# A change to a kernel

A Trainium2 kernel in raw Bass for eight cores. Each change is traced through the code before it is run; then its result is given, and at the end why.

## The inputs

From the reference program:

~~~python
kernel_name = 'mk_conv_seq_d4_conv_nchw512_r2_236206'
~~~

The reference program's inputs, by name, type and shape, before any split over the cores:

~~~text
x: float32 [8, 256, 32, 32]
L0_conv_gn_w: float32 [256]
L0_conv_gn_b: float32 [256]
L0_conv_wq: float32 [256, 256]
L0_conv_bq: float32 [256]
L0_conv_wk: float32 [256, 256]
L0_conv_bk: float32 [256]
L0_conv_wv: float32 [256, 256]
L0_conv_bv: float32 [256]
L0_conv_wp: float32 [256, 256]
L0_conv_bp: float32 [256]
L1_conv_gn_gamma: float32 [256]
L1_conv_gn_beta: float32 [256]
L1_conv_wq: float32 [256, 256]
L1_conv_bq: float32 [256]
L1_conv_wk: float32 [256, 256]
L1_conv_bk: float32 [256]
L1_conv_wv: float32 [256, 256]
L1_conv_bv: float32 [256]
L1_conv_wp: float32 [256, 256]
L1_conv_bp: float32 [256]
L2_conv_Wq: float32 [32, 256]
L2_conv_bq: float32 [32]
L2_conv_Wk: float32 [32, 256]
L2_conv_bk: float32 [32]
L2_conv_Wv: float32 [256, 256]
L2_conv_bv: float32 [256]
L2_conv_gamma: float32 [1]
L3_conv_w_proj: float32 [256, 768]
L3_conv_b_proj: float32 [768]
L3_conv_w_out: float32 [256, 256]
L3_conv_b_out: float32 [256]
~~~

## The kernel

This version passes the check below. Parts that the changes do not touch are left out, as marked.

~~~python
from contextlib import ExitStack
import concourse.bass as bass
from concourse import mybir
F32 = mybir.dt.float32
F32R = mybir.dt.float32r
ALU = mybir.AluOpType
ACT = mybir.ActivationFunctionType
AX_X = mybir.AxisListType.X
CORES = 8
P = 128
C = 256
CT = C // P
N = 1024
NT = N // P
CH = 512
NCH = N // CH
TCH = CH // P
GROUPS = 32
GN_EPS = 1e-6
D = 32
H = 8
HG = P // D
NG = H // HG
ST = 3 * D
SCALE_C = float(C) ** -0.5
SCALE_D = float(D) ** -0.5
DMA = 16
VW = C + 2
BLK = NG * NCH
STEPS3 = BLK * NT
RING3 = 3
PB3 = 5
PAIRS = HG * TCH
SINGLES = NCH * PAIRS
STEP_MAX = SINGLES // NT
LEAD = 4
MAX_FIRST = 4
PV_BANK, DEN_BANK, MAX_BANK = 3, 4, 5
MAX_BANKS = 3
# ... lines 40 to 47 stand in the diff
LAG = (2, 2, 3)
EARLY2 = {5: ((0, range(0, 3)),), 6: ((0, range(3, 6)),), 7: ((0, range(6, 8)), (1, range(0, 8)))}
SMALL = {}
for _l in range(2):
    for _name in ("gn_w", "gn_b", "bq", "bk", "bv", "bp"):
        SMALL[_l, _name] = (len(SMALL) * CT, CT)
_at = len(SMALL) * CT
for _key, _width in (((2, "bv"), CT), ((2, "gamma"), 1), ((2, "bq"), 1), ((2, "bk"), 1), ((3, "b"), 3 * NG), ((3, "b_out"), CT)):
# ... lines 56 to 58 left out
def build(nc, x, consts, small_dram, w_gn, w2, w3, out):
    ctx = ExitStack()
    with ctx:
# ... lines 62 to 67 left out
        banks = ctx.enter_context(nc.psum_tensor("banks", [P, 8, CH], F32))
        xa = sb("xa", [P, CT, N])
        h = sb("h", [P, CT, N])
        h_hi, h_lo = sb("h_hi", [P, CT, N], F32R), sb("h_lo", [P, CT, N], F32R)
# ... lines 72 to 93 left out
        w_qkv3 = [sb(f"w_qkv3_{s}", [P, 3, CT, C], F32R) for s in ("hi", "lo")]
# ... lines 95 to 97 left out
        ident, gmean = ident_mean[:, 0, :], ident_mean[:, 1, :]
        dev_mean = sb("dev_mean", [P, P])
# ... lines 100 to 103 left out
        t_b = sb("t_b", [P, 2])
        out_b = sb("out_b", [P, CT])
        def col(l, name):
            at, width = SMALL[l, name]
# ... lines 108 to 119 left out
        qk3 = [[(split_at[4 * g + 2 * part], split_at[4 * g + 2 * part + 1]) for part in range(2)] for g in range(NG)]
# ... lines 121 to 133 left out
        consts_loaded, small_loaded, x_loaded = sem("consts_loaded"), sem("small_loaded"), sems("x_loaded", CT)
        wqk_loaded, wvp_loaded, w2_loaded, w3_loaded, out_w_loaded = sems("wqk_loaded", 2), sems("wvp_loaded", 2), sem("w2_loaded"), sem("w3_loaded"), sem("out_w_loaded")
        ones_set, set_for_pool, bq_wide_set = sem("ones_set"), sem("set_for_pool"), sem("bq_wide_set")
        uw_made, vw_made, u_bias_made = (sems(n, 2) for n in ("uw_made", "vw_made", "u_bias_made"))
        uw_hi_done, uw_lo_done, vw_hi_done, vw_lo_done = (sems(n, 2) for n in ("uw_hi_done", "uw_lo_done", "vw_hi_done", "vw_lo_done"))
        u_bias_done, o_bias_made, o_bias_done = (sems(n, 2) for n in ("u_bias_done", "o_bias_made", "o_bias_done"))
        out_b_made, out_b_done = sem("out_b_made"), sem("out_b_done")
        gamma_done, ob2_done = sem("gamma_done"), sem("ob2_done")
        w2_hi, w2_lo, w3_hi, w3_lo = sem("w2_hi"), sem("w2_lo"), sem("w3_hi"), sem("w3_lo")
        chain = sem("chain")
        stats_made = sem("stats_made")
        dev_mean_set, bk_placed, t_bias_made = sem("dev_mean_set"), sem("bk_placed"), sem("t_bias_made")
# ... lines 146 to 149 left out
        hi_done, lo_done = sems("hi_done", 4), sems("lo_done", 4)
# ... lines 151 to 154 left out
        acc_made, x_new = sems("acc_made", 3), sems("x_new", 3)
        unit_made, unit_hi, unit_full, unit_lo = sem("unit_made"), sem("unit_hi"), sem("unit_full"), sem("unit_lo")
        stacked, pool_stacked, ones_placed = sems("stacked", len(STACKS)), sem("pool_stacked"), sem("ones_placed")
        first_made, first_done = sem("first_made"), sem("first_done")
        max3_made, max3_done, head_max_made, rows_made, rows_done = (sem(n) for n in ("max3_made", "max3_done", "head_max_made", "rows_made", "rows_done"))
        rows_placed = sems("rows_placed", BLK)
# ... lines 161 to 163 left out
        def tile(t):
            return slice(t * P, (t + 1) * P)
        def chunk(ch):
            return slice(ch * CH, (ch + 1) * CH)
        def pair(first):
            return banks[:, first:first + 2, :].rearrange("p a n -> p (a n)")
        def value_banks(j2):
            return 4 + 2 * (j2 % 2)
        def turned_half(part, it, half):
            return turned[:, it // TCH, part, half * TCH:(half + 1) * TCH, tile(it % TCH)]
        def turn_bank(half):
            return banks[:, 4 + half, :].rearrange("p (j n) -> p j n", n=P)
        def halves_turned(it, half):
            return NCH * it + half + 1
# ... lines 178 to 195 stand in the diff
            return probs3[PB3 - 1][:, k % HG, :]
        def stack_of(kind, g, ch):
            n = [k == kind and of == g and ch in chunks for k, of, chunks in STACKS].index(True)
            return stacked[n], 3 * DMA * (HG - POOL_HEADS if n == POOL_STACK else HG)
        def unit_index(kind, g, ch):
            return UNITS.index((kind, g, ch))
        RING = []
        for _s in range(STEPS3):
            if _s % NT == ROWS_AT + 1 and _s // NT + 1 < BLK:
                RING.append(("rows", _s // NT + 1, 0))
            RING += [("score", _s, hd) for hd in range(HG)]
        def ring(*use):
            n = RING.index(use)
            return n, banks[:, RING_BANK[n], :]
# ... lines 210 to 223 stand in the diff
            return banks[:, MAX_BANK + 1 + t, :]
        def rows_turned(n):
            return (ring3_full, ring("rows", n, 0)[0] + 1) if n else (rows_made, 1)
        def rows_copied(n):
            return (ring3_free, ring("rows", n, 0)[0] + 1) if n else (rows_done, 1)
        def sum_pairs(s):
            return range((s - SUM_AT) // 2, (s - SUM_AT) // 2 + 1) if s >= SUM_AT and s % 2 == 0 else range(0)
        def stack(eng, n, of_group, done):
            kind, g, chunks = STACKS[n]
            part = "qk".index(kind)
            lo_row, at = (2, 1)[part], slice(chunks[0] * CH, (chunks[-1] + 1) * CH)
            eng.wait_ge(unit_lo, qk_before(unit_index(kind, g, chunks[-1]) + 1))
            for hd in of_group:
                for r in range(3):
                    src = qk3[g][part][r == lo_row][D * hd:D * (hd + 1), at]
                    dst = stacks[g][part][D * r:D * (r + 1), chunks[0]:chunks[-1] + 1, hd, :]
                    src = src.rearrange("p (c n) -> p c n", n=CH)
                    eng.dma_start(dst.bitcast(F32), src.bitcast(F32)).then_inc(done, DMA)
        block = ctx.enter_context(nc.Block())
        @block.sync
        def _(sp):
            for t in range(CT):
                sp.dma_start(xa[:, t, :], x[:, t, :]).then_inc(x_loaded[t], DMA)
            for a in range(2):
                sp.dma_start(raw_qk[0][:, a, :, 0:C], w_gn[0][:, a]).then_inc(wqk_loaded[0], DMA)
            sp.dma_start(raw_vp[0], w_gn[0][:, 2:4]).then_inc(wvp_loaded[0], DMA)
            sp.wait_ge(x_loaded[CT - 1], DMA)
            sp.wait_ge(wqk_loaded[0], 2 * DMA)
            for a in range(2):
                sp.dma_start(raw_qk[1][:, a, :, 0:C], w_gn[1][:, a]).then_inc(wqk_loaded[1], DMA)
            sp.dma_start(raw_vp[1], w_gn[1][:, 2:4]).then_inc(wvp_loaded[1], DMA)
            sp.dma_start(raw2, w2).then_inc(w2_loaded, DMA)
            sp.dma_start(raw3, w3[:, 0:3]).then_inc(w3_loaded, DMA)
            sp.dma_start(out_w[:, :, :], w3[:, 3]).then_inc(out_w_loaded, DMA)
            def place_rows(n):
                sp.wait_ge(*rows_copied(n))
                dst = stacks[n // NCH][0][ST:ST + 1, n % NCH, :, :].rearrange("p h (t q) -> p (h t) q", q=P)
# ... lines 261 to 268 stand in the diff
                place_rows(n)
            for ch in range(NCH):
                for t in range(CT):
                    sp.wait_ge(out_done, CT * ch + t + 1)
                    sp.dma_start(out[:, t, chunk(ch)], xa[:, t, chunk(ch)]).then_inc(stored, DMA)
            sp.wait_ge(stored, DMA * NCH * CT)
        @block.tensor
        def _(pe):
            mm = nc.tensor.matmul
            def mm3(dst, lhs, rhs, first, last):
                for n, (i, j) in enumerate(((0, 0), (0, 1), (1, 0))):
                    ins = mm(dst, lhs[i], rhs[j], start=first and n == 0, stop=last and n == 2)
                return ins
            def halves(both, *at):
                return [b[at] for b in both]
            full = slice(0, P)
            h_both, u_both, v_both = (h_hi, h_lo), (u_hi, u_lo), (v_hi, v_lo)
            def make_u_weights(l):
                pe.wait_ge(wqk_loaded[l], 2 * DMA)
# ... lines 288 to 290 left out
                for t in range(CT):
                    for m in range(CT):
                        ins = mm(banks[:, UW_BANKS[t], 0:VW], wq[l][:, m, tile(t)], wk[l][:, m, :], start=m == 0, stop=m == CT - 1)
                    ins.then_inc(uw_made[l], 1)
            def make_v_weights(l, t):
                if t == 0:
                    pe.wait_ge(wvp_loaded[l], DMA)
                for m in range(CT):
                    ins = mm(banks[:, VW_BANK, t * C:(t + 1) * C], wv[l][:, m, tile(t)], wp[l][:, m, :], start=m == 0, stop=m == CT - 1)
                ins.then_inc(vw_made[l], 1)
            def make_u_bias(l):
                for t in range(CT):
                    for m in range(CT):
                        ins = mm(banks[:, BIAS_BANK, BIAS + t:BIAS + t + 1], wk[l][:, m, tile(t)], col(l, "bq")[:, m:m + 1], start=m == 0, stop=m == CT - 1)
# ... lines 305 to 310 stand in the diff
                ins.then_inc(t_bias_made, 1)
            def make_o_bias(l):
                pe.wait_ge(v_lo_done[l], 4)
                for t in range(CT):
                    for m in range(CT):
                        ins = mm(banks[:, O_BIAS_BANK, t:t + 1], wp[l][:, m, tile(t)], col(l, "bv")[:, m:m + 1], start=m == 0, stop=m == CT - 1)
                ins.then_inc(o_bias_made[l], 1)
            def make_out_bias():
                pe.wait_ge(out_w_loaded, DMA)
                pe.wait_ge(v_lo_done[2], 1)
                for t in range(CT):
                    for g in range(NG):
                        ins = mm(banks[:, VW_BANK, t:t + 1], out_w[:, g, tile(t)], col(3, "b")[:, 2 * NG + g:2 * NG + g + 1], start=g == 0, stop=g == NG - 1)
                ins.then_inc(out_b_made, 1)
            def group_mean(l):
                pe.wait_ge(mv_made[l], CT)
                pe.wait_ge(dev_mean_set, 1)
                mm(banks[:, DMEAN_BANK, 0:CT], dev_mean[:, :], mv[:, :, 0], start=True, stop=True).then_inc(dmean_made, 1)
                mm(banks[:, GMEAN_BANK, 0:CT], gmean, mv[:, :, 0], start=True, stop=True).then_inc(gmean_made, 1)
                mm(banks[:, GVAR_BANK, 0:CT], gmean, mv[:, :, 1], start=True, stop=False)
            def group_variance(l):
                pe.wait_ge(gvar_in, l + 1)
                mm(banks[:, GVAR_BANK, 0:CT], gmean, vv[:, :], start=False, stop=True).then_inc(gvar_made, 1)
            def convolve_u(l, k):
# ... lines 335 to 338 left out
                if l < 2:
                    if k == 3:
                        pe.wait_ge(vw_lo_done[l], 1)
                    for t in range(CT):
                        pe.wait_ge(hi_done[l], CT * ch + t + 1)
                        for i in range(2):
                            mm(banks[:, k, :], u_w[i][:, t, tile(which)], h_hi[:, t, chunk(ch)], start=t == 0 and i == 0, stop=False)
                    for t in range(CT):
                        pe.wait_ge(lo_done[l], CT * ch + t + 1)
                        ins = mm(banks[:, k, :], u_w[0][:, t, tile(which)], h_lo[:, t, chunk(ch)], start=False, stop=t == CT - 1)
                else:
                    for t in range(CT):
                        pe.wait_ge(lo_done[l], CT * ch + t + 1)
                        ins = mm3(banks[0:ST, k, :], halves(qk_w2, full, which, t), halves(h_both, full, t, chunk(ch)), t == 0, t == CT - 1)
                ins.then_inc(u_made[l], 1)
            def convolve_u_first(l):
                parts = [(which, t) for t in range(CT) for which in range(2)]
                for which, t in parts:
                    pe.wait_ge(uw_hi_done[l], t + 1)
                    pe.wait_ge(hi_done[l], t + 1)
# ... lines 359 to 362 left out
                for which, t in parts:
                    pe.wait_ge(lo_done[l], t + 1)
# ... lines 365 to 367 left out
            def convolve_values(l, j2):
# ... lines 369 to 372 left out
                if j2 == 1 and l:
                    pe.wait_ge(x_new[l - 1], CT * NCH)
                if j2 == 1 and l < 2:
                    pe.wait_ge(u_bias_done[l], 1)
# ... lines 377 to 386 left out
            def scores(l, it):
# ... lines 388 to 391 left out
                for half in range(NCH):
                    dst = banks[:, 2 * (it % 2) + half, :]
# ... lines 394 to 399 left out
            def turn(l, it):
                pe.wait_ge(p_done[l], it + 1)
                for half in range(NCH):
                    if it == 0:
                        pe.wait_ge(v_lo_done[l], 3)
                    else:
                        pe.wait_ge(turned_lo[l], halves_turned(it - 1, half))
# ... lines 407 to 409 left out
            def weigh(l, ch, mt, keys, tiles=(0, TCH)):
                at = slice(tiles[0] * P, tiles[1] * P)
                if keys[0] == 0:
                    if ch == 0 and mt == 1 and l < 2:
                        pe.wait_ge(o_bias_done[l], 1)
                    if mt == 0:
                        pe.wait_ge(turned_lo[l], halves_turned(TCH * ch + tiles[1] - 1, NCH - 1))
                    if ch == 0:
                        pe.wait_ge(v_lo_done[l], NT // 2)
                    else:
                        pe.wait_ge(x_new[l], mt + 1)
                for jt in keys:
                    ins = mm3(banks[:, 6 + mt, at], halves(v_both, full, jt, tile(mt)), [turned[:, ch, part, jt, at] for part in range(2)],
                              jt == 0, jt == NT - 1)
                if keys[-1] == NT - 1 and tiles[1] == TCH:
                    ins.then_inc(acc_made[l], 1)
            def attend(l):
                all_keys, early, late = range(NT), range(NT // 2), range(NT // 2, NT)
                if l < 2:
                    convolve_u_first(l)
# ... lines 430 to 435 stand in the diff
                    convolve_values(l, 1)
                else:
                    for k in range(4):
                        convolve_u(l, k)
                    convolve_values(l, 0)
# ... lines 441 to 462 left out
                else:
                    turn(l, NT - 3)
                    weigh(l, 0, 0, early, (2, TCH))
                    turn(l, NT - 2)
                    weigh(l, 0, 0, late, (2, TCH))
                    turn(l, NT - 1)
                    weigh(l, 0, 1, all_keys, (2, TCH))
                if l < 2:
                    weigh(l, 1, 0, all_keys)
                    weigh(l, 1, 1, all_keys)
            def keep_busy(count):
                for _ in range(count):
# ... lines 475 to 485 stand in the diff
            make_u_bias(0)
            attend(0)
            make_u_weights(1)
            group_mean(1)
            group_variance(1)
            for t in range(CT):
                make_v_weights(1, t)
# ... lines 493 to 541 stand in the diff
            def turn_max3(n):
                pe.wait_ge(head_max_made, n + 1)
                if n:
                    pe.wait_ge(ring3_free, ring_before(ring("rows", n, 0)[0]))
                mm(row_bank(n), head_max[:, n, :], ident, start=True, stop=True).then_inc(rows_turned(n)[0], 1)
            def score3(s, hd):
                n = s // NT
# ... lines 549 to 556 stand in the diff
                            pe.wait_ge(*stack_of("k", 0, key_chunk))
                    pe.wait_ge(ones_placed, g + 1)
                    pe.wait_ge(rows_placed[n], DMA)
                use, dst = ring("score", s, hd)
                before = ring_before(use)
                if before:
                    pe.wait_ge(ring3_free, before)
                if use == four_from:
                    pe.wait_ge(max3_done, (BLK - 1) * SINGLES)
                mm(dst, stacks[g][1][0:ST + 1, jt // TCH, hd, tile(jt % TCH)], stacks[g][0][0:ST + 1, ch, hd, :], start=True, stop=True).then_inc(ring3_full, 1)
            def weigh3(s):
                n, jt = s // NT, s % NT
# ... lines 569 to 571 left out
                if jt == 0 and n:
                    pe.wait_ge(pv3_copied, n)
                for hd in range(HG):
                    ins = mm(banks[D * hd:D * (hd + 1), PV_BANK, :], v3[:, jt, (n // NCH * HG + hd) * D:(n // NCH * HG + hd + 1) * D],
                             probs3[s % PB3][:, hd, :], start=jt == 0, stop=jt == NT - 1)
                ins.then_inc(pv3_made, 1)
            def add_denominators(s, first, last):
                for hd in range(HG):
                    ins = mm(banks[D * hd:D * (hd + 1), DEN_BANK, :], ones[:, :], probs3[s % PB3][:, hd, :], start=first, stop=last)
                return ins
# ... lines 582 to 587 stand in the diff
                ins.then_inc(sum3_used, 1)
            def project(ch, t, groups):
                pe.wait_ge(heads_div, groups[-1] * NCH + ch + 1)
                if ch:
                    pe.wait_ge(out_done, t + 1)
                elif t == 0:
                    pe.wait_ge(max3_done, (BLK - 1) * SINGLES)
                for group in groups:
                    ins = mm(proj_bank(t), out_w[:, group, tile(t)], heads[:, group, chunk(ch)], start=group == 0, stop=group == NG - 1)
                if groups[-1] == NG - 1:
                    ins.then_inc(proj_made, 1)
# ... lines 599 to 617 stand in the diff
            for c in range(maxima_before(0)):
                row_max3(c)
            for s in range(STEPS3):
                n, jt = s // NT, s % NT
                maxima = list(maxima_by(s))
                for hd in range(HG):
                    score3(s, hd)
                    for c in maxima[hd:hd + 1]:
                        row_max3(c)
                for c in maxima[HG:]:
                    row_max3(c)
                if s:
                    weigh3(s - 1)
                for k in sum_pairs(s):
# ... lines 632 to 647 stand in the diff
        def _(act):
            run = nc.scalar.activation
            act.dma_start(small[:, :], small_dram).then_inc(small_loaded, DMA)
            act.dma_start(ident_mean[:, :, :], consts).then_inc(consts_loaded, DMA)
            def split_u_weights(l, tiles=range(CT)):
                for t in tiles:
# ... lines 654 to 663 left out
            def normalise(l, ch):
                for t in range(CT):
                    act.wait_ge(norm_made[l], t + 1)
                    run(h_hi[:, t, chunk(ch)], xa[:, t, chunk(ch)], ACT.Identity, bias=gn_t[:, t:t + 1], scale=gn_s[:, t:t + 1]).then_inc(hi_done[l], 1)
            def split_input(l, ch, tiles=range(CT)):
                for t in tiles:
                    act.wait_ge(x_new[l - 1], CT * ch + t + 1)
                    run(h_hi[:, t, chunk(ch)], xa[:, t, chunk(ch)], ACT.Copy).then_inc(hi_done[l], 1)
            def split_u(l, k):
                which, ch = k % 2, k // 2
                act.wait_ge(u_made[l], k + 1)
                if l < 2:
                    if k == 0:
                        act.wait_ge(u_bias_done[l], 1)
                    run(u_hi[:, which, chunk(ch)], banks[:, k, :], ACT.Identity, bias=u_b[:, l, which:which + 1]).then_inc(u_hi_done[l], 1)
                else:
                    run((q2, k2)[which][:, chunk(ch)], banks[0:ST, k, :], ACT.Identity, bias=col(2, ("bq", "bk")[which])[0:ST, :]).then_inc(u_hi_done[l], 1)
            def split_values(l, j2):
                act.wait_ge(v_made[l], j2 + 1)
                first = value_banks(j2)
                run(v_hi[:, 2 * j2:2 * j2 + 2, :], banks[:, first:first + 2, 0:C], ACT.Copy).then_inc(v_hi_done[l], 1)
            def exps(l, it):
                act.wait_ge(bias_set[l], it + 1)
                if it >= PB:
                    act.wait_ge(turn_made[l], halves_turned(it - PB, NCH - 1))
                run(probs[:, it % PB, :], pair(2 * (it % 2)), ACT.Exp, bias=bias[:, it:it + 1], scale=SCALE_C if l < 2 else 1.0,
                    accum_out=den[:, it:it + 1]).then_inc(exp_done[l], 1)
            def split_turned(l, it):
                for half in range(NCH):
                    act.wait_ge(turn_made[l], halves_turned(it, half))
                    run(turned_half(0, it, half), turn_bank(half), ACT.Copy).then_inc(turned_hi[l], 1)
# ... lines 695 to 747 left out
            def unit_high(n):
                kind, g, at = UNITS[n]
# ... lines 750 to 752 left out
                else:
                    part = "qk".index(kind)
                    run(qk3[g][part][0][:, chunk(at)], unit_bank(n), ACT.Identity, bias=col(3, "b")[:, part * NG + g:part * NG + g + 1]).then_inc(unit_hi, 1)
            def unit_entire(n):
                kind, g, at = UNITS[n]
# ... lines 758 to 762 left out
                run(unit_whole(k), unit_bank(n), ACT.Identity, bias=col(3, "b")[:, part * NG + g:part * NG + g + 1]).then_inc(unit_full, 1)
            def copy_rows(n):
                act.wait_ge(*rows_turned(n))
                if n >= 2:
                    act.wait_ge(rows_placed[n - 2], DMA)
                run(max_rows[n % 2], row_bank(n), ACT.Copy, scale=-1.0).then_inc(rows_copied(n)[0], 1)
            def exp3(s):
                if s == PB3 - 1:
                    act.wait_ge(unit_lo, qk_before(len(UNITS)))
                if s >= PB3:
                    before = s - PB3
                    act.wait_ge(pv3_made, before + 1)
                    if before % 2:
                        act.wait_ge(sum3_done, before // 2 + 1)
                    else:
                        act.wait_ge(sum3_used, before // 2 + 1)
                for hd in range(HG):
                    use, src = ring("score", s, hd)
                    act.wait_ge(ring3_full, use + 1)
                    run(probs3[s % PB3][:, hd, :], src, ACT.Exp, scale=SCALE_D).then_inc(ring3_free, 1)
# ... lines 783 to 799 left out
            for s in range(STEPS3):
                n, jt = s // NT, s % NT
                exp3(s)
                if jt == 0 and n:
                    copy_heads(n - 1)
                if jt == ROWS_AT and n + 1 < BLK:
                    copy_rows(n + 1)
        @block.gpsimd
        def _(pool):
            tt = nc.gpsimd.tensor_tensor
            pool.wait_ge(set_for_pool, 1)
# ... lines 811 to 821 stand in the diff
                    tt(rden[:, it:it + 1], den[:, it:it + 1], neg_one[:, :], ALU.pow).then_inc(rden_done[l], 1)
                    pool.wait_ge(rden_done[l], it + 1)
                    tt(probs[:, it % PB, :], probs[:, it % PB, :], rden[:, it:it + 1].to_broadcast([P, N]), ALU.mult).then_inc(p_done[l], 1)
            for l in range(3):
                if l < 2:
                    pool.wait_ge(ve_made, l + 1)
                    tt(rstd[:, :], ve[:, :], neg_half[:, :], ALU.pow).then_inc(rstd_made, 1)
                if l == 0:
                    pool.wait_ge(w2_loaded, DMA)
                    tt(gamma_wv, raw_v2, col(2, "gamma").to_broadcast([P, CT * C]), ALU.mult).then_inc(gamma_done, 1)
# ... lines 832 to 836 left out
            def unit_low(n):
                kind, g, at = UNITS[n]
# ... lines 839 to 841 left out
                pool.wait_ge(unit_full, qk_before(n) + 1)
                tt(lo[:, chunk(at)], unit_whole(qk_before(n)), hi[:, chunk(at)].bitcast(F32), ALU.subtract).then_inc(unit_lo, 1)
# ... lines 844 to 846 left out
            pool.wait_ge(hi_done[3], CT + 1)
            tt(h_lo[:, 0, chunk(1)], xa[:, 0, chunk(1)], h_hi[:, 0, chunk(1)].bitcast(F32), ALU.subtract).then_inc(lo_done[3], 1)
# ... lines 849 to 852 left out
            pool.wait_ge(unit_lo, qk_before(len(UNITS)))
            for g in range(1, NG):
                place_ones(g)
            def sum_pair(k):
# ... lines 857 to 859 left out
                tt(both, both, other, ALU.add).then_inc(sum3_done, 1)
            def divide_heads(n):
                pool.wait_ge(inverted, (DIVIDE_PARTS - 1) * (n + 1))
                pool.wait_ge(pv3_copied, n + 1)
                tt(heads[:, n // NCH, chunk(n % NCH)], heads_raw, rden3[:, :], ALU.mult).then_inc(heads_div, 1)
# ... lines 865 to 869 left out
        def _(dve):
            tt, ts, stt = nc.vector.tensor_tensor, nc.vector.tensor_scalar, nc.vector.scalar_tensor_tensor
# ... lines 872 to 881 left out
            def statistics(ch, tiles=range(CT)):
                for t in tiles:
                    nc.vector.bn_stats(stats[:, t, ch, :], xa[:, t, chunk(ch)]).then_inc(stats_made, 1)
            def normalise(l):
                dve.wait_ge(stats_made, (l + 1) * CT * NCH)
# ... lines 887 to 896 left out
                for t in range(CT):
                    stt(out=gn_t[:, t:t + 1], in0=gm[:, t:t + 1], scalar=gn_s[:, t:t + 1], in1=col(l, "gn_b")[:, t:t + 1],
                        op0=ALU.mult, op1=ALU.subtract, reverse1=True).then_inc(norm_made[l], 1)
                dve.wait_ge(norm_made[l], CT)
            def split_normalised(l, ch):
                for t in range(CT):
                    ts(h[:, t, chunk(ch)], xa[:, t, chunk(ch)], gn_s[:, t:t + 1], gn_t[:, t:t + 1], ALU.mult, ALU.add).then_inc(h_made[l], 1)
                if l == 0 and ch == 0:
                    split_u_weights(0)
                for t in range(CT):
                    part = ch * CT + t + 1
                    dve.wait_ge(h_made[l], part)
                    dve.wait_ge(hi_done[l], part)
                    tt(h_lo[:, t, chunk(ch)], h[:, t, chunk(ch)], h_hi[:, t, chunk(ch)].bitcast(F32), ALU.subtract).then_inc(lo_done[l], 1)
            def split_input(l, ch, tiles=range(CT)):
                for t in tiles:
                    dve.wait_ge(hi_done[l], ch * CT + t + 1)
                    tt(h_lo[:, t, chunk(ch)], xa[:, t, chunk(ch)], h_hi[:, t, chunk(ch)].bitcast(F32), ALU.subtract).then_inc(lo_done[l], 1)
            def split_u_weights(l):
                for t in range(CT):
# ... lines 917 to 931 stand in the diff
                tt(o_b[:, l, :], banks[:, O_BIAS_BANK, 0:CT], col(l, "bp"), ALU.add).then_inc(o_bias_done[l], 1)
            def keep_out_bias():
                dve.wait_ge(out_b_made, 1)
                tt(out_b[:, :], banks[:, VW_BANK, 0:CT], col(3, "b_out"), ALU.add).then_inc(out_b_done, 1)
            def split_u(l, k):
                which, ch = k % 2, k // 2
                dve.wait_ge(u_hi_done[l], k + 1)
                if l < 2:
                    stt(out=u_lo[:, which, chunk(ch)], in0=banks[:, k, :], scalar=u_b[:, l, which:which + 1],
                        in1=u_hi[:, which, chunk(ch)].bitcast(F32), op0=ALU.add, op1=ALU.subtract).then_inc(u_lo_done[l], 1)
                else:
                    rows = (slice(2 * D, 3 * D), slice(D, 2 * D))[which]
                    low = u_hi[rows, which, chunk(ch)]
                    stt(out=low, in0=banks[rows, k, :], scalar=col(2, ("bq", "bk")[which])[rows, :], in1=low.bitcast(F32),
                        op0=ALU.add, op1=ALU.subtract).then_inc(u_lo_done[l], 1)
            def split_values(l, j2):
                first = value_banks(j2)
                dve.wait_ge(v_hi_done[l], j2 + 1)
                if l < 2:
                    ts(t_row[:, 2 * j2:2 * j2 + 2].unsqueeze(2), banks[:, first:first + 2, C:C + 1], t_b[:, l:l + 1], None, ALU.add).then_inc(t_made[l], 1)
                tt(v_lo[:, 2 * j2:2 * j2 + 2, :], banks[:, first:first + 2, 0:C], v_hi[:, 2 * j2:2 * j2 + 2, :].bitcast(F32), ALU.subtract).then_inc(v_lo_done[l], 1)
            def row_maximum(l, it):
                at = slice(it, it + 1)
                dve.wait_ge(s_made[l], it + 1)
                if l == 2:
                    nc.vector.tensor_reduce(bias[:, at], pair(2 * (it % 2)), AX_X, ALU.max, negate=True).then_inc(bias_set[l], 1)
                else:
# ... lines 959 to 961 left out
                    stt(out=bias[:, at], in0=full_max[:, at], scalar=t_row[:, at], in1=neg_scale[:, :], op0=ALU.subtract, op1=ALU.mult).then_inc(bias_set[l], 1)
            def split_turned(l, it):
                for half in range(NCH):
                    dve.wait_ge(turned_hi[l], halves_turned(it, half))
                    tt(turned_half(1, it, half), turn_bank(half), turned_half(0, it, half).bitcast(F32), ALU.subtract).then_inc(turned_lo[l], 1)
            def finish(l, ch, mt):
                dve.wait_ge(acc_made[l], ch * CT + mt + 1)
                stt(out=xa[:, mt, chunk(ch)], in0=banks[:, 6 + mt, :], scalar=o_b[:, l, mt:mt + 1], in1=xa[:, mt, chunk(ch)],
                    op0=ALU.add, op1=ALU.add).then_inc(x_new[l], 1)
# ... lines 971 to 1009 left out
            for t in range(CT):
                dve.wait_ge(x_loaded[t], DMA)
                for ch in range(NCH):
                    statistics(ch, [t])
            dve.wait_ge(small_loaded, DMA)
# ... lines 1015 to 1019 left out
            dve.wait_ge(x_new[0], CT)
# ... lines 1021 to 1023 left out
            tt(qk_w2[1].rearrange("p a t c -> p (a t c)"), raw_qk2, qk_w2[0].rearrange("p a t c -> p (a t c)").bitcast(F32), ALU.subtract).then_inc(w2_lo, 1)
            dve.wait_ge(w2_hi, 2)
            tt(v_w2[1].rearrange("p t c -> p (t c)"), gamma_wv, v_w2[0].rearrange("p t c -> p (t c)").bitcast(F32), ALU.subtract).then_inc(w2_lo, 1)
            for t in range(CT):
                finish(0, 1, t)
                dve.wait_ge(x_new[0], CT + t + 1)
# ... lines 1030 to 1036 left out
            for part in range(3):
                dve.wait_ge(w3_hi, part + 1)
                tt(w_qkv3[1][:, part], raw3[:, part], w_qkv3[0][:, part].bitcast(F32), ALU.subtract).then_inc(w3_lo, 1)
# ... lines 1040 to 1045 left out
            def row_max3(c):
                n, m = 1 + c // SINGLES, c % SINGLES
                dve.wait_ge(max3_made, c + 1)
                nc.vector.tensor_reduce(half_max[:, n % 2, m // NCH, m % NCH:m % NCH + 1], max_bank(c), AX_X, ALU.max).then_inc(max3_done, 1)
                if m == SINGLES - 1:
                    dve.wait_ge(max3_done, c + 1)
                    join_halves(n)
            def join_halves(n):
                nc.vector.tensor_reduce(head_max[:, n, :], half_max[:, n % 2, :, :], AX_X, ALU.max).then_inc(head_max_made, 1)
            def first_maxima(half, t):
# ... lines 1056 to 1062 stand in the diff
                        dve.wait_ge(sum3_used, (n + 1) * (NT // 2))
                    else:
                        dve.wait_ge(den3_made, 1)
                    if n:
                        dve.wait_ge(heads_div, n)
                    nc.vector.transpose(rden3[:, :], banks[:, DEN_BANK, :]).then_inc(inverted, 1)
# ... lines 1069 to 1074 left out
            def divide_last():
                n = BLK - 1
                dve.wait_ge(inverted, (DIVIDE_PARTS - 1) * BLK)
                dve.wait_ge(pv3_made, STEPS3)
                tt(heads[:, n // NCH, chunk(n % NCH)], banks[:, PV_BANK, :], rden3[:, :], ALU.mult).then_inc(heads_div, 1)
            def add_projection(ch, t):
                dve.wait_ge(proj_made, ch * CT + t + 1)
                stt(out=xa[:, t, chunk(ch)], in0=proj_bank(t), scalar=out_b[:, t:t + 1], in1=xa[:, t, chunk(ch)],
                    op0=ALU.add, op1=ALU.add).then_inc(out_done, 1)
# ... lines 1084 to 1088 left out
            dve.wait_ge(lo_done[3], CT + 1)
            split_input(3, 1, [1])
            first_maxima(0, 3)
            for t in range(TCH):
                first_maxima(1, t)
            dve.wait_ge(first_done, 2 * NCH * TCH)
# ... lines 1095 to 1097 left out
            for s in range(STEPS3):
                n, jt = s // NT, s % NT
                maxima = list(maxima_by(s))
                for c in maxima[0:2]:
                    row_max3(c)
                if n and 0 <= jt - DIVIDE_AT < DIVIDE_PARTS - 1:
# ... lines 1104 to 1114 stand in the diff
    import numpy as np
    import concourse.bacc as bacc
    from concourse.bass_utils import run_bass_kernel_spmd
    inputs = {name: np.asarray(a) for name, a in inputs.items()}
    nc = bacc.Bacc("TRN2", target_bir_lowering=False, num_devices=1, dynamic_dma_scratch_size=1024)
    def tiles(w):
# ... lines 1121 to 1152 left out
~~~

## The check

Each version is built for the chip and then run in the instruction-level simulator with its race detector on. The run must end, and the outputs must be finite and agree with the reference within bounds. A version can fail by a data race, a semaphore race, a deadlock, NaN or inf, wrong values, a read of memory that it has not written, or a refusal by the build. The simulator fills memory that was never written with NaN and refuses most reads of bytes that still belong to an earlier tile. The race detector takes semaphore waits and drains, with what follows from them, as order. Queue order serves between TensorE's matmuls and transposes, except in the row-tile case below; on another engine it does not order a compute instruction's write after an earlier compute instruction's read, whatever the distance. It also counts as data races, when nothing orders them, two engines on one PSUM bank and 32-partition quadrant, reads included; two matmuls from different row tiles of one tiling mode into one bank and quadrant; and two Pool instructions in which different Q7 cores both read or both write the same 16 partitions, the cores being counted from each operand's start partition. A wait on an engine's compute instruction covers its earlier compute instructions. Most reads of SBUF or PSUM bytes last written under another tensor's name are refused, padding included.

## Change 1, to the kernel above

~~~diff
--- before.py
+++ after.py
@@ -40,8 +40,7 @@
 SUM_AT = 4
 DIVIDE_AT = 3
 DIVIDE_PARTS = 4
-ROWS_AT = 4
-PROJ_AT = 7
+ROWS_AT = 5
 STACKS = [("q", 0, (0,)), ("k", 0, (0,)), ("k", 0, (1,)), ("q", 0, (1,)), ("k", 1, (0, 1)), ("q", 1, (0, 1))]
 POOL_STACK = 3
 POOL_HEADS = 2
@@ -178,18 +177,20 @@
         UW_BANKS, VW_BANK = (5, 3), 4
         BIAS_BANK, BIAS, T_BIAS = 6, 8, 10
         DMEAN_BANK, GMEAN_BANK, GVAR_BANK = 1, 2, 7
-        FILLER_BANK, FILLERS = 3, (27, 5, 3)
+        FILLER_BANK, FILLERS = 3, (35, 3)
         O_BIAS_BANK = 7
-        UNITS = [("q", 0, 0), ("k", 0, 0), ("v", 0, 0), ("v", 0, 1), ("k", 0, 1), ("q", 0, 1),
-                 ("q", 1, 0), ("k", 1, 0), ("v", 0, 2), ("v", 0, 3), ("k", 1, 1), ("q", 1, 1)]
-        UNIT_BANKS = (0, 1, 6, 7)
+        UNITS = [("q", 0, 0), ("k", 0, 0), ("k", 0, 1), ("q", 0, 1), ("v", 0, 0), ("v", 0, 1),
+                 ("v", 0, 2), ("v", 0, 3), ("k", 1, 0), ("q", 1, 0), ("k", 1, 1), ("q", 1, 1)]
+        UNIT_BANKS = (0, 1, 0, 1, 0, 1, 0, 1, 0, 1, 7, 4)
         BESIDE = 2
-        LATE = 1
-        FIRST_BANK = 2
-        START3 = [("unit", 2), ("unit", 3), ("unit", 4), ("unit", 5), ("first", 0), ("unit", 6), ("first", 1), ("unit", 7), ("first", 2),
-                  ("unit", 8), ("first", 3), ("unit", 9), ("unit", 10)]
+        LATE = 3
+        FIRST_BANKS = (2, 4, 0, 2, 4, 0, 2, 4, 6, 2, 4, 6, 2, 4, 6, 2)
         def unit_bank(n):
-            return banks[:, UNIT_BANKS[n % len(UNIT_BANKS)], :]
+            return banks[:, UNIT_BANKS[n], :]
+        def unit_before(n):
+            return max((k for k in range(n) if UNIT_BANKS[k] == UNIT_BANKS[n]), default=None)
+        def first_pair(half, t, at):
+            return FIRST_BANKS[NCH * (half * TCH + t) + at // 2]
         def qk_before(n):
             return sum(kind != "v" for kind, _, _ in UNITS[:n])
         def unit_whole(k):
@@ -210,14 +211,16 @@
         def ring_before(use):
             return max((n + 1 for n in range(use) if RING_BANK[n] == RING_BANK[use]), default=0)
         def maxima_before(s):
-            return min(MAX_FIRST + (STEP_MAX + 2) * s, STEP_MAX * (s + LEAD), (BLK - 1) * SINGLES)
+            return min(MAX_FIRST + (STEP_MAX + 1) * s, STEP_MAX * (s + LEAD), (BLK - 1) * SINGLES)
         def maxima_by(s):
             return range(maxima_before(s), maxima_before(s + 1))
         WIDE_FROM = min(s for s in range(STEPS3) if maxima_before(s) == (BLK - 1) * SINGLES) + 1
         four_from = RING.index(("score", WIDE_FROM, 0))
         RING_BANK = [n % RING3 if n < four_from else (MAX_BANK, 0, 1, 2)[(n - four_from) % 4] for n in range(len(RING))]
+        def max_bank_number(c):
+            return MAX_BANK + c % MAX_BANKS
         def max_bank(c):
-            return banks[:, MAX_BANK + c % MAX_BANKS, :]
+            return banks[:, max_bank_number(c), :]
         def row_bank(n):
             return (ring("rows", n, 0)[1] if n else banks[:, PV_BANK, :])[0:PAIRS, 0:P]
         def proj_bank(t):
@@ -261,8 +264,8 @@
                 sp.dma_start(dst.bitcast(F32), max_rows[n % 2].bitcast(F32)).then_inc(rows_placed[n], DMA)
             for n in range(POOL_STACK):
                 stack(sp, n, range(HG), stacked[n])
+            place_rows(0)
             stack(sp, POOL_STACK, range(POOL_HEADS, HG), stacked[POOL_STACK])
-            place_rows(0)
             for n in range(POOL_STACK + 1, len(STACKS)):
                 stack(sp, n, range(HG), stacked[n])
             for n in range(1, BLK):
@@ -305,6 +308,7 @@
                 ins.then_inc(u_bias_made[l], 1)
             def make_t_biases():
                 pe.wait_ge(bq_wide_set, 2)
+                pe.wait_ge(u_bias_done[0], 1)
                 for l in range(2):
                     for m in range(CT):
                         ins = mm(banks[:, BIAS_BANK, T_BIAS + l:T_BIAS + l + 1], bq_wide[:, l, m, :], col(l, "bk")[:, m:m + 1], start=m == 0, stop=m == CT - 1)
@@ -430,6 +434,7 @@
                     if l == 0:
                         for t in range(CT):
                             make_v_weights(0, t)
+                        make_t_biases()
                     for k in range(2, 4):
                         convolve_u(l, k)
                     convolve_values(l, 0)
@@ -475,11 +480,9 @@
                     mm(banks[:, FILLER_BANK, :], filler[:, 0:P], filler, start=True, stop=True)
             pe.wait_ge(filler_set, 1)
             keep_busy(FILLERS[0])
-            make_t_biases()
-            keep_busy(FILLERS[1])
             pe.wait_ge(consts_loaded, DMA)
             group_mean(0)
-            keep_busy(FILLERS[2])
+            keep_busy(FILLERS[1])
             group_variance(0)
             make_u_weights(0)
             pe.wait_ge(small_loaded, DMA)
@@ -493,49 +496,64 @@
             make_u_bias(1)
             attend(1)
             attend(2)
-            def convolve3(n):
+            def convolve3(n, tiles=range(CT)):
                 kind, g, at = UNITS[n]
                 dst = unit_bank(n)
-                pe.wait_ge(lo_done[3], CT * ((at if kind != "v" else at // 2) + 1))
-                if n == 0:
-                    pe.wait_ge(w3_lo, 3)
-                if BESIDE <= n < 2 * BESIDE:
-                    pe.wait_ge(x_new[2], CT + 1 + n - BESIDE)
-                if n >= 4:
-                    if UNITS[n - 4][0] == "v":
-                        pe.wait_ge(unit_hi, n - 3)
-                    else:
-                        pe.wait_ge(unit_full, qk_before(n - 3))
+                ch = at if kind != "v" else at // 2
+                if tiles[0] == 0:
+                    if n == 0:
+                        pe.wait_ge(w3_lo, 3)
+                    if n == BESIDE:
+                        pe.wait_ge(first_done, NCH * (TCH - 1))
+                    before = unit_before(n)
+                    if before is not None:
+                        if UNITS[before][0] == "v":
+                            pe.wait_ge(unit_hi, before + 1)
+                        else:
+                            pe.wait_ge(unit_full, qk_before(before + 1))
                 if kind == "v":
+                    pe.wait_ge(lo_done[3], CT * (ch + 1))
                     for e in range(2):
                         for t in range(CT):
                             ins = mm3(dst[:, e * C:(e + 1) * C], halves(h_both, full, t, tile(2 * at + e)), halves(w_qkv3, full, 2, t), t == 0, t == CT - 1)
                 else:
-                    for t in range(CT):
-                        ins = mm3(dst, halves(w_qkv3, full, "qk".index(kind), t, tile(g)), halves(h_both, full, t, chunk(at)), t == 0, t == CT - 1)
-                ins.then_inc(unit_made, 1)
+                    w_both = halves(w_qkv3, full, "qk".index(kind))
+                    for t in tiles:
+                        pe.wait_ge(hi_done[3], CT * ch + t + 1)
+                        for i in range(2):
+                            mm(dst, w_both[i][:, t, tile(g)], h_hi[:, t, chunk(at)], start=t == 0 and i == 0, stop=False)
+                        pe.wait_ge(lo_done[3], CT * ch + t + 1)
+                        ins = mm(dst, w_both[0][:, t, tile(g)], h_lo[:, t, chunk(at)], start=False, stop=t == CT - 1)
+                if tiles[-1] == CT - 1:
+                    ins.then_inc(unit_made, 1)
             def first_maxima(half, t):
                 pe.wait_ge(unit_hi, 1 + unit_index("k", 0, half))
-                if half or t:
-                    pe.wait_ge(first_done, NCH * (half * TCH + t))
+                group = half * TCH + t
+                if group:
+                    pe.wait_ge(first_done, NCH * group - 1)
+                if group == 1:
+                    pe.wait_ge(unit_full, BESIDE)
                 for hd in range(HG):
                     rows = slice(D * hd, D * (hd + 1))
-                    ins = mm(banks[:, FIRST_BANK + hd, :], qk3[0][0][0][rows, tile(t)], qk3[0][1][0][rows, chunk(half)], start=True, stop=True)
+                    ins = mm(banks[:, first_pair(half, t, hd) + hd % 2, :], qk3[0][0][0][rows, tile(t)], qk3[0][1][0][rows, chunk(half)], start=True, stop=True)
                     if hd % 2:
                         ins.then_inc(first_made, 1)
             def row_max3(c):
                 n, m = 1 + c // SINGLES, c % SINGLES
                 hd, t, half = m // (NCH * TCH), m // NCH % TCH, m % NCH
                 g, ch = n // NCH, n % NCH
+                by_pool = STACKS[POOL_STACK] == ("q", g, (ch,))
+                if m == (POOL_HEADS * NCH * TCH if by_pool else 0):
+                    pe.wait_ge(*stack_of("q", g, ch))
                 if m == 0:
-                    pe.wait_ge(*stack_of("q", g, ch))
-                    pe.wait_ge(pool_stacked, 3 * POOL_HEADS * DMA)
+                    if by_pool:
+                        pe.wait_ge(pool_stacked, 3 * POOL_HEADS * DMA)
                     for key_chunk in range(NCH):
                         pe.wait_ge(*stack_of("k", g, key_chunk))
                 if c == 0:
                     pe.wait_ge(first_done, 2 * NCH * TCH)
-                    pe.wait_ge(unit_hi, len(UNITS))
-                    pe.wait_ge(unit_full, qk_before(len(UNITS)))
+                if max_bank_number(c) == UNIT_BANKS[len(UNITS) - 2] and c < MAX_BANKS:
+                    pe.wait_ge(unit_full, qk_before(len(UNITS) - 1))
                 if c >= MAX_BANKS:
                     pe.wait_ge(max3_done, c - MAX_BANKS + 1)
                 mm(max_bank(c), stacks[g][0][0:ST, ch, hd, tile(t)], stacks[g][1][0:ST, half, hd, :], start=True, stop=True).then_inc(max3_made, 1)
@@ -549,8 +567,7 @@
                 g, ch, jt = n // NCH, n % NCH, s % NT
                 if jt == 0 and hd == 0:
                     if n == 0:
-                        pe.wait_ge(unit_full, qk_before(len(UNITS)))
-                        pe.wait_ge(unit_hi, len(UNITS))
+                        pe.wait_ge(unit_full, qk_before(len(UNITS) - 2))
                         pe.wait_ge(first_done, 2 * NCH * TCH)
                         pe.wait_ge(*stack_of("q", 0, 0))
                         for key_chunk in range(NCH):
@@ -582,6 +599,8 @@
             def denominators(k):
                 n, at = k // (NT // 2), k % (NT // 2)
                 pe.wait_ge(sum3_done, k + 1)
+                if k == 0:
+                    pe.wait_ge(unit_full, qk_before(len(UNITS)))
                 if at == 0 and n:
                     pe.wait_ge(inverted, (DIVIDE_PARTS - 1) * (n - 1) + 1)
                 ins = add_denominators(2 * k, at == 0, at == NT // 2 - 1)
@@ -599,19 +618,23 @@
             weigh(2, 1, 0, range(NT // 2))
             for n in range(BESIDE):
                 convolve3(n)
-            weigh(2, 1, 0, range(NT // 2, NT))
+            weigh(2, 1, 0, range(NT // 2, 6))
             first_maxima(0, 0)
+            weigh(2, 1, 0, range(6, NT))
+            first_maxima(0, 1)
             weigh(2, 1, 1, range(3))
-            first_maxima(0, 1)
-            weigh(2, 1, 1, range(3, 6))
             first_maxima(0, 2)
-            weigh(2, 1, 1, range(6, NT))
+            weigh(2, 1, 1, range(3, NT))
             first_maxima(0, 3)
-            for what, n in START3:
-                if what == "unit":
-                    convolve3(n)
-                else:
-                    first_maxima(1, n)
+            convolve3(2)
+            convolve3(3, range(1))
+            first_maxima(1, 0)
+            convolve3(3, range(1, CT))
+            for t in range(1, TCH):
+                convolve3(3 + t)
+                first_maxima(1, t)
+            for n in range(3 + TCH, len(UNITS) - LATE):
+                convolve3(n)
             turn_max3(0)
             for n in range(len(UNITS) - LATE, len(UNITS)):
                 convolve3(n)
@@ -632,16 +655,15 @@
                     denominators(k)
                 if jt == ROWS_AT and n + 1 < BLK:
                     turn_max3(n + 1)
-                if n == BLK - 1 and jt == PROJ_AT:
-                    for t in range(CT):
-                        project(0, t, range(NG))
-            for t in range(CT):
-                project(1, t, range(1))
+            project(0, 0, range(NG))
             denominators(STEPS3 // 2 - 2)
             add_denominators(STEPS3 - 2, False, False)
             pe.wait_ge(ring3_free, ring("score", STEPS3 - 1, HG - 1)[0] + 1)
             add_denominators(STEPS3 - 1, False, True).then_inc(den3_made, 1)
             weigh3(STEPS3 - 1)
+            project(0, 1, range(NG))
+            for t in range(CT):
+                project(1, t, range(1))
             for t in range(CT):
                 project(1, t, range(1, NG))
         @block.scalar
@@ -811,11 +833,11 @@
             pool.wait_ge(small_loaded, DMA)
             for l in range(2):
                 nc.gpsimd.tensor_copy(wk[l][:, :, C:VW], col(l, "bk").unsqueeze(2).to_broadcast([P, CT, VW - C])).then_inc(bk_placed, 1)
+            pool.wait_ge(consts_loaded, DMA)
+            tt(dev_mean[:, :], ident, gmean, ALU.subtract).then_inc(dev_mean_set, 1)
             for l in range(2):
                 tt(bq_wide[:, l, :, :], ones[:, 0:1].unsqueeze(2).to_broadcast([P, CT, P]), col(l, "bq").unsqueeze(2).to_broadcast([P, CT, P]),
                    ALU.mult).then_inc(bq_wide_set, 1)
-            pool.wait_ge(consts_loaded, DMA)
-            tt(dev_mean[:, :], ident, gmean, ALU.subtract).then_inc(dev_mean_set, 1)
             def attend(l):
                 for it in range(NT):
                     pool.wait_ge(exp_done[l], it + 1)
@@ -917,15 +939,15 @@
                     dve.wait_ge(uw_hi_done[l], t + 1)
                     tt(u_w[1][:, t, :], banks[:, UW_BANKS[t], 0:C], u_w[0][:, t, :].bitcast(F32), ALU.subtract).then_inc(uw_lo_done[l], 1)
             def split_v_weights(l):
+                if l == 0:
+                    dve.wait_ge(t_bias_made, 1)
+                    nc.vector.tensor_copy(t_b[:, :], banks[:, BIAS_BANK, T_BIAS:T_BIAS + 2])
                 dve.wait_ge(vw_hi_done[l], 1)
                 for t in range(CT):
                     tt(v_w[1][:, t, C:VW], banks[:, UW_BANKS[t], C:VW], v_w[0][:, t, C:VW].bitcast(F32), ALU.subtract)
                 tt(v_w[1][:, :, 0:C], banks[:, VW_BANK, :].rearrange("p (t c) -> p t c", t=CT), v_w[0][:, :, 0:C].bitcast(F32), ALU.subtract).then_inc(vw_lo_done[l], 1)
             def keep_u_bias(l):
                 dve.wait_ge(u_bias_made[l], 1)
-                if l == 0:
-                    dve.wait_ge(t_bias_made, 1)
-                    nc.vector.tensor_copy(t_b[:, :], banks[:, BIAS_BANK, T_BIAS:T_BIAS + 2])
                 nc.vector.tensor_copy(u_b[:, l, :], banks[:, BIAS_BANK, BIAS:BIAS + CT]).then_inc(u_bias_done[l], 1)
             def keep_o_bias(l):
                 dve.wait_ge(o_bias_made[l], 1)
@@ -1056,7 +1078,8 @@
                 of_heads = half_max[:, 0, :, half].rearrange("p (h t) -> p h t", h=HG)
                 for at in range(0, HG, 2):
                     dve.wait_ge(first_made, NCH * (half * TCH + t) + at // 2 + 1)
-                    nc.vector.tensor_reduce(of_heads[:, at:at + 2, t], banks[:, FIRST_BANK + at:FIRST_BANK + at + 2, :], AX_X, ALU.max).then_inc(first_done, 1)
+                    first = first_pair(half, t, at)
+                    nc.vector.tensor_reduce(of_heads[:, at:at + 2, t], banks[:, first:first + 2, :], AX_X, ALU.max).then_inc(first_done, 1)
             def invert_denominators(n, part):
                 if part == 0:
                     if n < BLK - 1:
@@ -1104,11 +1127,11 @@
                     invert_denominators(n - 1, jt - DIVIDE_AT)
                 for c in maxima[2:]:
                     row_max3(c)
-            for t in range(CT):
-                add_projection(0, t)
+            add_projection(0, 0)
             for part in range(DIVIDE_PARTS - 1):
                 invert_denominators(BLK - 1, part)
             divide_last()
+            add_projection(0, 1)
             for t in range(CT):
                 add_projection(1, t)
 def kernel(**inputs):
~~~

### Trace

1. Hunks in order.
   - Constants: `ROWS_AT` 4→5, `PROJ_AT` gone.
   - Tables: `FILLERS`, `UNITS`, `UNIT_BANKS`, `LATE` 1→3, `FIRST_BANKS`, `unit_before`, `first_pair`.
   - `maxima_before` slope 6→5, and `max_bank_number`.
   - sync: `place_rows(0)` goes before stack 3.
   - PE: `make_t_biases` waits `u_bias_done[0]` and moves into `attend(0)`; fillers change.
   - PE: `convolve3`, `first_maxima` and `row_max3` get new waits and banks; `score3` waits are reduced; `denominators` gains a wait.
   - PE: the layer-3 opening is reordered and the tail projections move.
   - Pool: `dev_mean` goes before `bq_wide`.
   - DVE: the `t_b` copy moves to `split_v_weights`; `first_maxima` banks change; the tail is reordered.

2. T biases in bank 6, columns 10 and 11. Does their `start=True` disturb the u bias in columns 8 and 9? By the Trainium skill's PSUM page, a first matmul clears the written-bits of the whole bank, not its data. The u-bias groups are complete, and `pe.wait_ge(u_bias_done[0], 1)` orders DVE's read first. DVE's later read of `t_b` must end before `convolve_values(0, 1)` writes banks 6 and 7. `convolve_u(0, 3)` waits `vw_lo_done[0]`, which DVE raises after the copy. Between them PE writes only bank 2. `split_values` reads `t_b` after `v_hi_done`, which follows the same wait.

3. Could this deadlock? PE has issued `make_u_bias(0)` and the v weights, so only `keep_u_bias(0)` is needed before DVE's `split_v_weights(0)`. DVE's call order is left out. The printed ACT `split_u` needs `u_bias_done` for its first unit, so an early `keep_u_bias` is consistent with it. The small inputs are waited for before `make_u_bias(0)`. Pool's swapped instructions share no written operand.

4. Banks of the first maxima, pairs p0..p15: 2,4 | 0,2 | 4,0 | 2,4 | 6,2 | 4,6 | 2,4 | 6,2. Group g waits `first_done` ≥ 2g−1, so pairs up to 2g−2 are read. Where a bank is reused, pair 2g reuses the bank of 2g−3, and pair 2g+1 that of 2g−2.
   - Group 1: waits 1; p3 reuses p0.
   - Group 4: waits 7; p9 reuses p6.
   - Group 7: waits 13; p14 reuses p11 and p15 reuses p12.

   The row tile for a bank now changes: bank 2 gets hd 0, then hd 2. That would be a row-tile conflict if unordered, but the same waits order each pair of writes through DVE's read.

5. First entry to each bank. Group 0 takes 2 to 5. Banks 4 and 5 held layer 2's turned halves, and the earlier `weigh(2, 1, 0, …)` waited `turned_lo` up to 16. Group 1 takes 0 and 1, which hold units 0 and 1; `unit_full` ≥ 2 covers both ACT reads. Group 4 takes 6 and 7, the accumulators. The removed `x_new[2]` wait leaves a question. `convolve3(2)` at chunk 1 waits `lo_done[3]` ≥ 4, and the chunk-1 splits require `x_new[2]` up to 4. So DVE has finished reading both banks, and this closes through the data.

6. Units. Unit 2 (bank 0) waits `first_done` ≥ 6, which includes p5 in banks 0 and 1, and `unit_full` ≥ 1. Unit 3 waits `unit_full` ≥ 2. Its group is split around `first_maxima(1, 0)`, which writes 6, 7, 2 and 3, so bank 1's bits stay. Only tile 0 has `start`, only tile 1 has `stop` and the increment. Unit 8 waits `unit_hi` ≥ 7, unit 9 `unit_hi` ≥ 8. Units 10 (bank 7) and 11 (bank 4) follow `turn_max3(0)`, which waits `head_max_made` and thus all 16 `first_done`. That also frees bank 3 for the rows.

7. Waits removed in `score3`. Ring banks are 0 to 2. `qk_before(10)` is 6, covering units 8 and 9 in banks 0 and 1. The v units 4 to 7 are covered by PE's own `unit_hi` ≥ 8 before unit 9, so `v3` is written before `weigh3`. Bank 7: c=2 gives 5+2=7 and waits `unit_full` ≥ 7. Bank 4: `denominators(0)` waits 8. Banks 5 and 6 were freed at `first_done` 16.

8. Order of PE against DVE at the opening. `weigh(…, 6, NT)` raises the first accumulator's semaphore before group 1. Group 2 waits `first_done` ≥ 3, and the second accumulator completes before group 3 waits 5. These are weaker than the old thresholds. DVE's lines 1084 to 1088 are left out. ACT's order of `unit_entire(0)` and `unit_entire(1)` against the chunk-1 split, and Pool's low units before `h_lo`, are also unprinted. The new `unit_full` ≥ 2 before the second `weigh` depends on that order, and nothing printed contradicts it. The first four q/k units keep their q/k numbers 0 to 3.

9. Stacks. n=1 is q, group 0, chunk 1, the Pool stack. At m=0 the wait is `pool_stacked` ≥ 96 (heads 0, 1). At m=16, hd = 2 and sync's share is waited for. Other n wait `stack_of` at m=0. `place_rows(0)` before stack 3 needs the first maxima and the units that PE convolves before `turn_max3(0)`, and none of these waits for sync's share of stack 3, so there is no cycle.

10. Maxima counts: before(0)=4, before(5)=29, before(6)=34, before(14)=min(74,72)=72, before(20)=96. With `ROWS_AT` 5, `turn_max3(1)` after step 5 needs 32 and 34 are issued. `turn_max3(2)` after step 13 needs 64 and has 72. `turn_max3(3)` after step 21 needs 96, complete. The ring puts rows before steps 6, 14 and 22, matching PE and ACT. WIDE_FROM is 21, and bank 5 is guarded there by `max3_done` 96. `half_max[1]` is rewritten from c=64 in step 12, after PE waited `head_max_made` ≥ 2 in step 5, which orders the write after the join's read.

11. DVE's divide part 0 at jt=3 needs `sum3_used` for a k that PE issues at jt=2 of the same block. The fifth maximum of a step comes after the scores on PE and in `maxima[2:]` on DVE, with no cycle.

12. Tail. `project(0, 0)` waits `heads_div` ≥ 3 and `max3_done` 96 and uses bank 6. DVE adds it, inverts after `den3_made`, and divides after `pv3_made` 32; PE issues `weigh3(31)` before `project(0, 1)`. Then `project(1, 0)` needs `out_done` 1, and `project(1, 1)` needs 2, which follows `divide_last` without needing that projection. `proj_made` keeps the order 1,2,3,4. Partial groups in banks 6 and 7 resume without `start`. Pool's and DVE's `heads_div` increments stay ordered through DVE's own `heads_div` wait in `invert_denominators`.

13. Forecast: no printed line yields a fault. The riskiest new access is group 4's write to banks 6 and 7, closed by `pe.wait_ge(lo_done[3], CT * ch + t + 1)` in `convolve3(2)`. The residual risk is a deadlock from the unprinted ACT, Pool or DVE call order. A pass is expected.

Verdict before the run: it passes the check (chance of passing: 80 in 100).

### Result

The version passed the check. It also gave the right result on a Trainium2 chip.

## Why change 1 passed

A near version failed with a data race:

~~~text
PsumBankConflict: PSUM bank conflict (core 0): PE WRITE(banks) and the earlier DVE READ(banks) both use PSUM bank 6, partitions 0-31, and nothing orders them: the earlier instruction is DVE instruction #23 and engine PE is only synchronized with DVE instructions through #22.
Prior Instruction I-3224 : DVE TensorCopy wait:S[u_bias_made0]>=1 out=[dt.float32@u_b_set:[[4, 128], [1, 2]]] in=[dt.float32@banks_set+3080:[[4096, 128], [1, 2]]]  update:S[u_bias_done0]++1
[cut]
~~~

From that version to this one:

~~~diff
--- before.py
+++ after.py
@@ -309,4 +309,5 @@
             def make_t_biases():
                 pe.wait_ge(bq_wide_set, 2)
+                pe.wait_ge(u_bias_done[0], 1)
                 for l in range(2):
                     for m in range(CT):
~~~

The easiest place to break is bank 6. `make_u_bias` writes columns 8 and 9 there (`BIAS`), and DVE's `keep_u_bias` copies them out. `make_t_biases()` now runs inside `attend(0)` and writes columns 10 and 11 (`T_BIAS`) of the same bank. The columns are disjoint, but the check counts two unordered accesses by two engines to one PSUM bank and quadrant as a data race, and the Trainium skill's PSUM page says that a different address in the same bank and quadrant still collides. `pe.wait_ge(u_bias_done[0], 1)` holds PE until DVE's copy has completed.

The near version lacks only that line. Its message names the DVE TensorCopy that waits for `u_bias_made0` and reads `banks_set+3080`, which is 6 · 512 + 8: bank 6, column 8. It says that PE is synchronized with DVE only through #22, while the copy is #23. The PE instruction is cut; likely it is the first matmul of `make_t_biases`. Its other wait, `bq_wide_set`, is raised by Pool and orders nothing against DVE's copy.

The copy itself waits only for `u_bias_made[0]`, which PE has issued earlier. What DVE runs ahead of the copy is left out of the print, but the passing run shows that the new wait closes no cycle. On the other side, `split_v_weights(0)` reads the T biases before it raises `vw_lo_done[0]`. `convolve_u(0, 3)` waits for that before `convolve_values(0, 1)` writes banks 6 and 7.

The trace in hindsight. The forecast was right. Step 2 decided it: it quoted the wait, placed both bias pairs in bank 6 and followed DVE's second read through `vw_lo_done[0]` to the next write of the bank. It leaned on written-bits and said only that the wait "orders DVE's read first"; the bank and quadrant rule behind that order was not spelled out.

Steps 3 and 8 rested on left-out lines: DVE's order around `keep_u_bias(0)`, and ACT's, Pool's and DVE's order at the opening of the last layer. The pass settles that these orders neither deadlock nor race in the check. The separate chip run gave the right result.

To carry over. When a small TensorE product is moved later and shares a PSUM bank with another result, check that TensorE waits for every other engine's read of that bank and quadrant, even of different columns, and that those reads need nothing issued after the wait.
